# A change to a kernel

A Trainium2 kernel in Tile for eight cores. Each change is traced through the code before it is run; then its result is given, and at the end why.

## The inputs

From the reference program:

~~~python
kernel_name = 'mk_adj_resnorm_d4_adj_256_89f9fb'
~~~

The reference program's inputs, by name, type and shape, before any split over the cores:

~~~text
x: bfloat16 [16, 1024, 256]
adj: bfloat16 [16, 1024, 1024]
L0_gnn_W_q: bfloat16 [256, 256]
L0_gnn_W_k: bfloat16 [256, 256]
L0_gnn_W_v: bfloat16 [256, 256]
L0_gnn_W_e: bfloat16 [8, 1]
L0_gnn_W_o: bfloat16 [256, 256]
L1_gnn_gamma: bfloat16 [256]
L1_gnn_beta: bfloat16 [256]
L1_gnn_W_self: bfloat16 [256, 256]
L1_gnn_W_neigh: bfloat16 [256, 256]
L2_gnn_W_rel: bfloat16 [256, 256]
L2_gnn_b_rel: bfloat16 [256]
L2_gnn_W_root: bfloat16 [256, 256]
L2_gnn_ln_gamma: bfloat16 [256]
L2_gnn_ln_beta: bfloat16 [256]
L3_gnn_eps: bfloat16 [1]
L3_gnn_W1: bfloat16 [256, 512]
L3_gnn_b1: bfloat16 [512]
L3_gnn_W2: bfloat16 [512, 256]
L3_gnn_b2: bfloat16 [256]
~~~

## The kernel

This version passes the check below.

~~~python
from collections import deque
from contextlib import ExitStack
import concourse.bass as bass
from concourse import mybir
from concourse.masks import make_identity
from concourse.replica_groups import get_cc_xor_peer_info
BF = mybir.dt.bfloat16
F32 = mybir.dt.float32
I32 = mybir.dt.int32
ACT = mybir.ActivationFunctionType
ALU = mybir.AluOpType
PSUM = bass.MemoryType.PSUM
BIG = 1e30
EPS = 1e-5
SAFE = 1e25
NB, T, D, H, HD = 2, 8, 256, 8, 32
IB = 256
DVE_HEADS = ((), ())
def input_shard_spec():
    ax = ("core_a", "core_b", "hbm")
    return {"x": (ax, None, None), "adj": (ax, None, None)}
def kernel(tc, ins, outs):
    with ExitStack() as es:
        _body(tc, tc.nc, ins, outs, es)
def _body(tc, nc, ins, outs, es):
    nc.scalar.preload_act_table_set("natural_log_exp_and_others")
    const = es.enter_context(tc.tile_pool(name="const", bufs=1))
    sb = es.enter_context(tc.tile_pool(name="sb", bufs=2))
    small = es.enter_context(tc.tile_pool(name="small", bufs=4))
    ps_ = es.enter_context(tc.tile_pool(name="ps", bufs=1, space=PSUM))
    aside = []
    def slot(tag, bufs):
        own = {"y": "as", "xh": "ap", "aT": "ap", "w": "am", "a": "apT", "xx": "an"}.get(tag, tag + "_b")
        return {"tag": own, "bufs": 1} if aside else {"tag": tag, "bufs": bufs}
    def bank(shape, dt, tag="mm"):
        if aside:
            tag = "sc"
        return ps_.tile(shape, dt, name=tag, tag=tag, bufs={"sc": 5, "mm": 3}[tag])
    xnat = [const.tile([128, T, D], BF, name=f"x0_{b}") for b in range(NB)]
    nat = {}
    def load_x(b):
        nc.sync.dma_start(out=xnat[b][:], in_=ins["x"][b].rearrange("(p t) f -> p t f", t=T))
    def load_adj(b, c):
        nat[b, c] = sb.tile([128, 2, 1024], BF, name="nat", tag="nat", bufs=3)
        nc.sync.dma_start(out=nat[b, c][:], in_=ins["adj"][b].rearrange("(p t) j -> p t j", t=T)[:, 2 * c : 2 * c + 2, :])
    def load_w(name, kt, cols, eng, temp=False):
        w = sb.tile([128, kt, cols], BF, name="P", tag="P", bufs=8) if temp else const.tile([128, kt, cols], BF, name="w_" + name)
        eng.dma_start(out=w[:], in_=ins[name].rearrange("(k p) o -> p k o", p=128))
        return w
    load_x(0)
    we_b = const.tile([128, H], BF, name="we_b")
    nc.scalar.dma_start(out=we_b[:], in_=ins["L0_gnn_W_e"].rearrange("h o -> (o h)").partition_broadcast(128))
    wk, wq = (load_w("L0_gnn_W_" + c, 2, D, nc.scalar, True) for c in "kq")
    load_adj(0, 0)
    wv = load_w("L0_gnn_W_v", 2, D, nc.scalar, True)
    load_adj(0, 1)
    wo = load_w("L0_gnn_W_o", 2, D, nc.sync, True)
    load_adj(0, 2)
    warm = sb.tile([128, 512], BF, name="P", tag="P", bufs=8)
    ident = const.tile([128, 128], BF, name="ident")
    make_identity(nc, ident[:])
    pow2 = const.tile([128, H], F32, name="pow2")
    for h in range(H):
        nc.gpsimd.memset(pow2[:, h : h + 1], float(1 << h))
    eps_t = const.tile([128, 1], F32, name="eps_t")
    nc.gpsimd.memset(eps_t[:], EPS)
    vx = [const.tile([128, T, H, HD + 1], BF, name=f"vx{b}") for b in range(NB)]
    for b in range(NB):
        nc.gpsimd.memset(vx[b][:, :, :, HD : HD + 1], 1.0)
    wef = const.tile([128, H], F32, name="wef")
    neg = const.tile([128, H], F32, name="neg")
    sgn = const.tile([128, H], F32, name="sgn")
    mask = const.tile([128, 1], F32, name="mask")
    maski = const.tile([128, 1], I32, name="maski")
    diag = const.tile([128, H, 128], BF, name="diag")
    def edge_weights():
        nc.vector.tensor_copy(out=wef[:], in_=we_b[:])
        nc.vector.tensor_scalar(out=neg[:], in0=wef[:], scalar1=0.0, scalar2=None, op0=ALU.is_lt)
        nc.vector.tensor_scalar(out=sgn[:], in0=neg[:], scalar1=-2.0, scalar2=1.0, op0=ALU.mult, op1=ALU.add)
        nc.vector.tensor_tensor(out=neg[:], in0=neg[:], in1=pow2[:], op=ALU.mult)
        nc.vector.reduce_sum(out=mask[:], in_=neg[:], axis=mybir.AxisListType.X)
        nc.vector.tensor_copy(out=maski[:], in_=mask[:])
        nc.vector.tensor_tensor(out=wef[:], in0=wef[:], in1=sgn[:], op=ALU.mult)
        nc.vector.tensor_scalar(out=wef[:], in0=wef[:], scalar1=1e-20, scalar2=None, op0=ALU.max)
        nc.vector.tensor_tensor(out=wef[:], in0=wef[:], in1=sgn[:], op=ALU.mult)
        for h in range(H):
            nc.vector.tensor_scalar(out=diag[:, h, :], in0=ident[:], scalar1=wef[:, h : h + 1], scalar2=None, op0=ALU.mult)
    def signs(eng, heads):
        v = eng.value_load(maski[0:1, 0:1], min_val=0, max_val=255)
        return {h: eng.snap((v >> h) & 1, min_val=0, max_val=1) for h in heads}
    wT = {}
    def w_transpose(nm, w, eng, tag="sc"):
        ps = bank([128, 2, D], BF, tag)
        for kt in range(2):
            for ot in range(2):
                nc.tensor.transpose(ps[:, kt, ot * 128 : (ot + 1) * 128], w[:, ot, kt * 128 : (kt + 1) * 128], ident[:])
        wT[nm] = const.tile([128, 2, D], BF, name=f"wT{nm}")
        eng(out=wT[nm][:], in_=ps[:])
    adjT = [const.tile([128, T, 1024], BF, name=f"adjT{b}") for b in range(NB)]
    qT = [const.tile([128, 2, 1024], BF, name=f"qT{b}") for b in range(NB)]
    kT = [const.tile([128, 2, 1024], BF, name=f"kT{b}") for b in range(NB)]
    s_in = [const.tile([128, T], F32, name=f"s_in{b}") for b in range(NB)]
    s_out = [const.tile([128, T], F32, name=f"s_out{b}") for b in range(NB)]
    apn = {}
    for b in range(NB):
        nc.gpsimd.memset(s_out[b][:], 0.0)
    xT = [None] * NB
    def cp(e, out, in_):
        (nc.scalar.copy if e == "A" else nc.vector.tensor_copy)(out=out, in_=in_)
    def x_transpose(b, tag, e):
        xT[b] = sb.tile([128, 2, 1024], BF, name="xT", tag="xT", bufs=1)
        for f in range(2):
            ps = bank([128, 1024], BF, tag)
            for t in range(T):
                nc.tensor.transpose(ps[:, t * 128 : (t + 1) * 128], xnat[b][:, t, f * 128 : (f + 1) * 128], ident[:])
            cp(e[f], xT[b][:, f, :], ps[:])
    def proj(b, nm, hg, ih, tag, e):
        dst = (qT if nm == "q" else kT)[b]
        ps = bank([128, 512], F32, tag)
        sl = slice(ih * 512, (ih + 1) * 512)
        for k in range(2):
            nc.tensor.matmul(ps[:], wT[nm][:, k, hg * 128 : (hg + 1) * 128], xT[b][:, k, sl], start=(k == 0), stop=(k == 1))
        if nm == "k":
            cp(e, dst[:, hg, sl], ps[:])
        elif e == "A":
            nc.scalar.mul(out=dst[:, hg, sl], in_=ps[:], mul=HD**-0.5)
        else:
            nc.vector.tensor_scalar(out=dst[:, hg, sl], in0=ps[:], scalar1=HD**-0.5, scalar2=None, op0=ALU.mult)
    def vproj(b, j2, tag, e):
        ps = bank([128, 2, D], F32, tag)
        for u in range(2):
            for k in range(2):
                jt = j2 * 2 + u
                nc.tensor.matmul(ps[:, u, :], xT[b][:, k, jt * 128 : (jt + 1) * 128], wT["v"][:, k, :], start=(k == 0), stop=(k == 1))
        cp(e, vx[b][:, j2 * 2 : j2 * 2 + 2, :, 0:HD], ps[:].rearrange("p u (h d) -> p u h d", d=HD))
    def adj_T(b, c, u, tag, e):
        ps = bank([128, T, 128], BF, tag)
        for tj in range(T):
            nc.tensor.transpose(ps[:, tj, :], nat[b, c][:, u, bass.DynSlice(tj, 128, T)], ident[:])
        t = 2 * c + u
        cp(e, adjT[b][:, :, t * 128 : (t + 1) * 128], ps[:])
    def adj_mask(b, c, u, pool_an):
        if u == 0:
            apn[b, c] = sb.tile([128, 2, T, IB], BF, name="apn", tag="apn", bufs=2)
        src = adjT[b][:, :, (2 * c + u) * 128 : (2 * c + u + 1) * 128]
        us = slice(u * 128, (u + 1) * 128)
        m = sb.tile([128, T, 128], BF, name="msk", tag="msk", bufs=2)
        nc.vector.tensor_scalar(out=m[:], in0=src, scalar1=0.0, scalar2=-BIG, op0=ALU.is_equal, op1=ALU.mult)
        nc.vector.tensor_tensor(out=apn[b, c][:, 0, :, us], in0=src, in1=m[:], op=ALU.add)
        (nc.gpsimd if pool_an else nc.vector).tensor_tensor(out=apn[b, c][:, 1, :, us], in0=src, in1=m[:], op=ALU.subtract)
    def pool_sum(dst, src, n, length):
        t = sb.tile([128, 1024], F32, name="tree", tag="tree", bufs=1)
        v = t[:, 0 : n * length // 2].rearrange("p (n l) -> p n l", n=n)
        half = length // 2
        nc.gpsimd.tensor_tensor(out=v, in0=src[:, :, 0:half], in1=src[:, :, half:length], op=ALU.add)
        while half > 2:
            half //= 2
            nc.gpsimd.tensor_tensor(out=v[:, :, 0:half], in0=v[:, :, 0:half], in1=v[:, :, half : 2 * half], op=ALU.add)
        nc.gpsimd.tensor_tensor(out=dst, in0=v[:, :, 0], in1=v[:, :, 1], op=ALU.add)
    def degrees(b, c):
        pool_sum(s_in[b][:, 2 * c : 2 * c + 2], nat[b, c][:], 2, 1024)
        z = small.tile([128, T], F32, name="dg", tag="dg")
        pool_sum(z[:], adjT[b][:, :, c * 256 : (c + 1) * 256], T, 256)
        nc.gpsimd.tensor_tensor(out=s_out[b][:], in0=z[:], in1=s_out[b][:], op=ALU.add)
    def inv_sqrt(dst, sg, n):
        z = small.tile([128, n], F32, name="z", tag=f"z{n}")
        nc.vector.tensor_scalar(out=z[:], in0=dst, scalar1=0.0, scalar2=None, op0=ALU.is_equal)
        nc.vector.tensor_tensor(out=dst, in0=dst, in1=z[:], op=ALU.add)
        nc.vector.tensor_scalar(out=z[:], in0=z[:], scalar1=-sg, scalar2=sg, op0=ALU.mult, op1=ALU.add)
        yield
        nc.scalar.activation(out=dst, in_=dst, func=ACT.Ln)
        nc.scalar.activation(out=dst, in_=dst, func=ACT.Exp, scale=-0.5)
        yield
        nc.vector.tensor_tensor(out=dst, in0=dst, in1=z[:], op=ALU.mult)
    att = {}
    ones = const.tile([128, 1], BF, name="ones")
    nc.gpsimd.memset(ones[:], 1.0)
    flag = const.tile([1, 1], I32, name="flag")
    rs = const.tile([128, NB, 4, 2, 2, 4], F32, name="rs")
    def attention(b):
        pend = deque()
        def av(n):
            while len(pend) > n:
                ib, hg, jp, r, p, acc = pend.popleft()
                for u in range(2):
                    for it in range(2):
                        first = jp == 0 and u == 0 and r == 0 and it == 0
                        last = jp == 3 and u == 1 and r == 3 and it == 1
                        if first:
                            acc.append(bank([128, 2, 4, HD + 1], F32, "mm"))
                        nc.tensor.matmul(acc[0][:, it, r, :], p[:, u, it * 128 : (it + 1) * 128], vx[b][:, jp * 2 + u, hg * 4 + r, :],
                                         start=first, stop=last, skip_group_check=True)
                if jp == 3 and r == 3:
                    w = rs[:, b, ib, hg, :, :]
                    nc.vector.reciprocal(out=w, in_=acc[0][:, :, :, HD])
                    nc.vector.tensor_tensor(out=att[b, ib][:, :, hg * 128 : (hg + 1) * 128].rearrange("p t (h d) -> p t h d", d=HD),
                                            in0=acc[0][:, :, :, 0:HD], in1=w.unsqueeze(3).to_broadcast([128, 2, 4, HD]), op=ALU.mult)
        for ib in range(4):
            isl = slice(ib * IB, (ib + 1) * IB)
            att[b, ib] = sb.tile([128, 2, D], BF, name="att", tag="att", bufs=3)
            for hg in range(2):
                acc = []
                for jp in range(4):
                    j0 = jp * 2
                    lag = len(pend)
                    sc = [None] * 4
                    def bias(r, sel):
                        return apn[b, ib][:, bass.ds(sel[hg * 4 + r], 1), j0 : j0 + 2, :].rearrange("p o j i -> p (o j) i")
                    for r in range(4):
                        sc[r] = bank([128, 2, IB], F32, "sc")
                        if r not in DVE_HEADS[b]:
                            nc.tensor.matmul(sc[r][:], diag[:, hg * 4 + r, :], bias(r, sel_pe), start=True, stop=False, skip_group_check=True)
                        if r < 3:
                            lag -= 1
                            av(max(lag, 2))
                    for u in range(2):
                        for r in range(4):
                            nc.tensor.matmul(sc[r][:, u, :], kT[b][32 * r : 32 * r + 32, hg, (j0 + u) * 128 : (j0 + u + 1) * 128],
                                             qT[b][32 * r : 32 * r + 32, hg, isl], start=(u == 0 and r in DVE_HEADS[b]), stop=(u == 1),
                                             tile_position=(32 * r, 0), skip_group_check=True)
                    av(2)
                    for r in range(4):
                        h = hg * 4 + r
                        if r in DVE_HEADS[b]:
                            nc.vector.scalar_tensor_tensor(out=sc[r][:], in0=bias(r, sel_dve), scalar=wef[:, h : h + 1], in1=sc[r][:], op0=ALU.mult, op1=ALU.add)
                    for r in range(4):
                        p = sb.tile([128, 2, IB], BF, name="P", tag="P", bufs=8)
                        nc.scalar.activation(out=p[:], in_=sc[r][:], func=ACT.Exp)
                        pend.append((ib, hg, jp, r, p, acc))
                    yield
        av(0)
        yield
    def ln(y, xo, xh=None):
        n = 2 if xh is None else 4
        st = small.tile([128, 2, 6], F32, name="st", **slot("st", 4))
        mv = small.tile([128, 2, 2], F32, name="mv", **slot("mv", 4))
        ve = small.tile([128, 4], F32, name="ve", **slot("ve", 4))
        nmr = small.tile([128, 2], F32, name="nmr", **slot("nmr", 4))
        for u in range(2):
            nc.vector.bn_stats(out=st[:, u, :], in_=y[:, u, :])
            nc.vector.bn_aggr(out=mv[:, u, :], in_=st[:, u, :])
        nc.vector.tensor_scalar(out=ve[:, 0:2], in0=mv[:, :, 1], scalar1=EPS, scalar2=None, op0=ALU.add)
        if xh is not None:
            nc.vector.reciprocal(out=ve[:, 2:4], in_=ve[:, 0:2])
            nc.vector.tensor_tensor(out=ve[:, 2:4], in0=ve[:, 2:4], in1=mv[:, :, 1], op=ALU.mult)
            nc.vector.tensor_scalar(out=ve[:, 2:4], in0=ve[:, 2:4], scalar1=EPS, scalar2=None, op0=ALU.add)
        yield
        nc.scalar.activation(out=ve[:, 0:n], in_=ve[:, 0:n], func=ACT.Ln)
        nc.scalar.activation(out=ve[:, 0:n], in_=ve[:, 0:n], func=ACT.Exp, scale=-0.5)
        yield
        nc.vector.scalar_tensor_tensor(out=nmr[:], in0=mv[:, :, 0], scalar=-1.0, in1=ve[:, 0:2], op0=ALU.mult, op1=ALU.mult)
        for u in range(2):
            nc.vector.tensor_scalar(out=xo[:, u, :], in0=y[:, u, :], scalar1=ve[:, u : u + 1], scalar2=nmr[:, u : u + 1], op0=ALU.mult, op1=ALU.add)
        if xh is not None:
            for u in range(2):
                nc.vector.tensor_scalar(out=xh[:, u, :], in0=xo[:, u, :], scalar1=ve[:, 2 + u : 3 + u], scalar2=None, op0=ALU.mult)
    class Lazy(dict):
        def __init__(self, tag, shape, bufs):
            self.tag, self.shape, self.bufs = tag, shape, bufs
        def __missing__(self, b):
            self[b] = sb.tile(self.shape, BF, name=self.tag, tag=self.tag, bufs=self.bufs)
            return self[b]
    xs = Lazy("xs", [128, T, D], 2)
    hT = Lazy("hT", [128, 2, 1024], 2)
    us = [Lazy("us", [128, T, D], 3) for _ in range(2)]
    W = {}
    done = set()
    chains = []
    def start(ch):
        next(ch)
        if aside:
            for _ in ch:
                pass
        else:
            chains.append(ch)
    def tsl(c):
        return slice(2 * c, 2 * c + 2)
    def new(tag, dt, bufs):
        return sb.tile([128, 2, D], dt, name=tag, **slot(tag, bufs))
    def to_T(b, c, src, g, be, e):
        ps = bank([128, 2, 256], BF)
        for f in range(2):
            for u in range(2):
                nc.tensor.transpose(ps[:, f, u * 128 : (u + 1) * 128], src[:, u, f * 128 : (f + 1) * 128], ident[:])
        for f in range(2):
            dst = hT[b][:, f, c * 256 : (c + 1) * 256]
            if e == "A":
                nc.scalar.activation(out=dst, in_=ps[:, f, :], func=ACT.Identity, scale=g[:, f : f + 1], bias=be[:, f : f + 1])
            else:
                nc.vector.tensor_scalar(out=dst, in0=ps[:, f, :], scalar1=g[:, f : f + 1], scalar2=be[:, f : f + 1], op0=ALU.mult, op1=ALU.add)
    def weight_mm(ps, b, c, w, start=True, stop=True):
        for u in range(2):
            t = 2 * c + u
            for k in range(2):
                nc.tensor.matmul(ps[:, u, :], hT[b][:, k, t * 128 : (t + 1) * 128], w[:, k, :], start=start and k == 0, stop=stop and k == 1)
    def post(b, c, again=False):
        ps = bank([128, 2, 256], BF)
        for f in range(2):
            for u in range(2):
                nc.tensor.transpose(ps[:, f, u * 128 : (u + 1) * 128], att[b, c][:, u, f * 128 : (f + 1) * 128], ident[:])
        aT = sb.tile([128, 2, 256], BF, name="aT", **slot("aT", 2))
        nc.vector.tensor_copy(out=aT[:], in_=ps[:])
        isq = iter((1, 2)) if again else inv_sqrt(s_in[b][:, 2 * c : 2 * c + 2], 1.0, 2)
        next(isq)
        yield -0.3
        ps = bank([128, 2, D], F32)
        for u in range(2):
            for k in range(2):
                nc.tensor.matmul(ps[:, u, :], aT[:, k, u * 128 : (u + 1) * 128], wT["o"][:, k, :], start=(k == 0), stop=(k == 1))
        y, xh = new("y", F32, 3), new("xh", BF, 3)
        nc.vector.tensor_tensor(out=y[:], in0=ps[:], in1=xnat[b][:, tsl(c), :], op=ALU.add)
        next(isq)
        l = ln(y, xs[b][:, tsl(c), :], xh)
        next(l)
        yield -0.55
        yield -0.01
        next(l)
        next(isq, None)
        yield -0.05
        next(l, None)
        yield -0.05
        to_T(b, c, xh, W["g1"], W["be1"], "D")
        yield -0.3
        yield -0.01
        ps = bank([128, 2, D], F32)
        weight_mm(ps, b, c, W["wn"])
        for u in range(2):
            t = 2 * c + u
            nc.vector.tensor_scalar(out=us[0][b][:, t, :], in0=ps[:, u, :], scalar1=s_in[b][:, t : t + 1], scalar2=None, op0=ALU.mult)
        done.add(("post", b, c))
        yield -0.55
    def out_of_range():
        n = NB * 64
        ok = small.tile([128, n], F32, name="ok", tag="ok", bufs=1)
        cnt = small.tile([128, 1], F32, name="cnt", tag="cnt", bufs=1)
        cntb = small.tile([128, 1], BF, name="cntb", tag="cntb", bufs=1)
        r = rs[:].rearrange("p n a b c d -> p (n a b c d)")
        nc.vector.tensor_scalar(out=ok[:], in0=r, scalar1=1.0 / SAFE, scalar2=None, op0=ALU.is_ge)
        nc.vector.scalar_tensor_tensor(out=ok[:], in0=r, scalar=SAFE, in1=ok[:], op0=ALU.is_le, op1=ALU.mult)
        nc.vector.reduce_sum(out=cnt[:], in_=ok[:], axis=mybir.AxisListType.X)
        nc.vector.tensor_copy(out=cntb[:], in_=cnt[:])
        for _ in range(4):
            yield -0.01
        ps = bank([128, 1], F32)
        nc.tensor.matmul(ps[0:1, :], cntb[:], ones[:], start=True, stop=True)
        nc.vector.tensor_scalar(out=flag[:], in0=ps[0:1, :], scalar1=128.0 * n - 0.5, scalar2=None, op0=ALU.is_lt)
    def exact_attention(b, c):
        att[b, c] = new("att", BF, 1)
        for u in range(2):
            t = 2 * c + u
            an = sb.tile([128, 1024], BF, name="an", tag="an", bufs=1)
            nc.sync.dma_start(out=an[:], in_=ins["adj"][b].rearrange("(p t) j -> p t j", t=T)[:, t, :])
            av = an[:].rearrange("p (q j) -> p j q", j=T)
            m = sb.tile([128, T, 128], BF, name="am", tag="am", bufs=1)
            nc.vector.tensor_scalar(out=m[:], in0=av, scalar1=0.0, scalar2=-BIG, op0=ALU.is_equal, op1=ALU.mult)
            for h in range(H):
                hg, r = h // 4, h % 4
                sc = sb.tile([128, T, 128], F32, name="as", tag="as", bufs=1)
                for jh in range(2):
                    ps = bank([128, 4, 128], F32, "sc")
                    nc.tensor.matmul(ps[:], qT[b][32 * r : 32 * r + 32, hg, t * 128 : (t + 1) * 128], kT[b][32 * r : 32 * r + 32, hg, jh * 512 : (jh + 1) * 512],
                                     start=True, stop=True, tile_position=(32 * r, 0))
                    sl = slice(4 * jh, 4 * jh + 4)
                    nc.vector.scalar_tensor_tensor(out=sc[:, sl, :], in0=av[:, sl, :], scalar=wef[:, h : h + 1], in1=ps[:], op0=ALU.mult, op1=ALU.add)
                nc.vector.tensor_tensor(out=sc[:], in0=sc[:], in1=m[:], op=ALU.add)
                mx = small.tile([128, 2], F32, name="mx", tag="mx")
                nc.vector.reduce_max(out=mx[:, 0:1], in_=sc[:].rearrange("p a b -> p (a b)"), axis=mybir.AxisListType.X)
                nc.vector.tensor_scalar(out=mx[:, 0:1], in0=mx[:, 0:1], scalar1=-1.0, scalar2=None, op0=ALU.mult)
                p = sb.tile([128, T, 128], BF, name="ap", tag="ap", bufs=1)
                nc.scalar.activation(out=p[:], in_=sc[:], func=ACT.Exp, bias=mx[:, 0:1], accum_out=mx[:, 1:2])
                nc.vector.reciprocal(out=mx[:, 1:2], in_=mx[:, 1:2])
                ps = bank([128, T, 128], BF, "sc")
                for jt in range(T):
                    nc.tensor.transpose(ps[:, jt, :], p[:, jt, :], ident[:])
                pT = sb.tile([128, T, 128], BF, name="apT", tag="apT", bufs=1)
                nc.vector.tensor_copy(out=pT[:], in_=ps[:])
                ps = bank([128, HD], F32, "sc")
                for jt in range(T):
                    nc.tensor.matmul(ps[:], pT[:, jt, :], vx[b][:, jt, h, 0:HD], start=(jt == 0), stop=(jt == T - 1))
                nc.vector.tensor_scalar(out=att[b, c][:, u, h * HD : (h + 1) * HD], in0=ps[:], scalar1=mx[:, 1:2], scalar2=None, op0=ALU.mult)
    def guard():
        bad = nc.values_load(flag[0:1, 0:1], min_val=0, max_val=1)
        with tc.If(bad > 0, preferred_fallthrough_block=False):
            aside.append(1)
            us[0][0] = us[0][1]
            for b in range(NB):
                for c in range(4):
                    exact_attention(b, c)
                    for _ in post(b, c, True):
                        pass
                for layer in (layer1, layer2) + ((layer3,) if b == 0 else ()):
                    for _ in layer(b):
                        pass
            aside.pop()
    def chain1(b, c, ps, w):
        for u in range(2):
            t = 2 * c + u
            nc.vector.scalar_tensor_tensor(out=w[:, u, :], in0=ps[:, u, :], scalar=s_out[b][:, t : t + 1], in1=w[:, u, :], op0=ALU.mult, op1=ALU.add)
        yield
        yield
        a = new("a", F32, 2)
        nc.scalar.activation(out=a[:], in_=w[:], func=ACT.Abs)
        nc.scalar.activation(out=a[:], in_=a[:], func=ACT.Exp, scale=-1.0)
        yield
        nc.scalar.activation(out=a[:], in_=a[:], func=ACT.Ln, bias=1.0)
        nc.vector.scalar_tensor_tensor(out=w[:], in0=w[:], scalar=0.0, in1=xs[b][:, tsl(c), :], op0=ALU.max, op1=ALU.add)
        yield
        y, xh = new("y", F32, 3), new("xh", BF, 3)
        nc.vector.tensor_tensor(out=y[:], in0=w[:], in1=a[:], op=ALU.add)
        l = ln(y, xs[b][:, tsl(c), :], xh)
        next(l)
        yield
        yield
        next(l)
        yield
        next(l, None)
        for _ in range(5 if b else 1):
            yield
        to_T(b, c, xh, W["g2"], W["be2"], "A")
        yield
        yield
        ps = bank([128, 2, D], F32)
        weight_mm(ps, b, c, W["wrel"])
        nc.scalar.copy(out=us[1][b][:, tsl(c), :], in_=ps[:])
        done.add(("l1", b, c))
    def chain2(b, c, ps):
        y, xx = new("y", F32, 3), new("xx", BF, 2)
        nc.vector.tensor_scalar(out=xx[:], in0=xs[b][:, tsl(c), :], scalar1=2.0, scalar2=None, op0=ALU.mult)
        nc.vector.scalar_tensor_tensor(out=y[:], in0=ps[:], scalar=0.0, in1=xx[:], op0=ALU.max, op1=ALU.add)
        l = ln(y, xs[b][:, tsl(c), :])
        next(l)
        yield
        yield
        next(l)
        yield
        next(l, None)
        done.add(("l2", b, c))
    def chain3(b, c, ps):
        y = new("y", F32, 3)
        nc.vector.tensor_tensor(out=y[:], in0=ps[:], in1=xs[b][:, tsl(c), :], op=ALU.add)
        l = ln(y, us[1][b][:, tsl(c), :])
        next(l)
        yield
        yield
        next(l)
        yield
        next(l, None)
        done.add(("l3", b, c))
        if b and ("l3", b, c ^ 1) in done:
            gather(b, [c & 2, c | 1])
    def all_done(*key):
        return all(key + (c,) in done for c in range(4))
    def layer1(b):
        ws = {}
        def product(c):
            ws[c] = new("w", F32, 4)
            ps = bank([128, 2, D], F32)
            weight_mm(ps, b, c, W["wsum"])
            nc.scalar.copy(out=ws[c][:], in_=ps[:])
        if not aside:
            for c in range(3):
                while ("post", b, c) not in done:
                    yield 0
                product(c)
                yield 0.55
        while not all_done("post", b):
            yield 0
        for c in range(4):
            if c not in ws:
                product(c)
                yield 0.55
            ps = bank([128, 2, D], F32)
            for u in range(2):
                t = 2 * c + u
                for jt in range(T):
                    nc.tensor.matmul(ps[:, u, :], adjT[b][:, jt, t * 128 : (t + 1) * 128], us[0][b][:, jt, :], start=(jt == 0), stop=(jt == T - 1))
                if u == 1:
                    start(chain1(b, c, ps, ws[c]))
                yield 1.05
    def layer2(b):
        for c in range(4):
            ps = bank([128, 2, D], F32)
            for u in range(2):
                t = 2 * c + u
                nc.tensor.matmul(ps[:, u, :], one_row[:], W["brel"][:], start=True, stop=False)
                for k in range(2):
                    nc.tensor.matmul(ps[:, u, :], hT[b][:, k, t * 128 : (t + 1) * 128], W["wroot"][:, k, :], start=False, stop=False)
                for jt in range(T):
                    nc.tensor.matmul(ps[:, u, :], adjT[b][:, jt, t * 128 : (t + 1) * 128], us[1][b][:, jt, :], start=False, stop=(jt == T - 1))
                if u == 1:
                    start(chain2(b, c, ps))
                yield 1.45
    hid, h3s = {}, {}
    def layer3(b):
        x3 = xs[b]
        if not aside:
            h3s[b] = sb.tile([128, 2, 1024], BF, name="h3", tag="xT", bufs=1)
        h3 = h3s[b]
        def agg(ih, f):
            ps = bank([128, 512], F32)
            for jt in range(T):
                nc.tensor.matmul(ps[:], x3[:, jt, f * 128 : (f + 1) * 128], adjT[b][:, jt, ih * 512 : (ih + 1) * 512], start=(jt == 0), stop=False)
                if jt == 3:
                    yield 1.05
            for u in range(4):
                nc.tensor.matmul(ps[:, u * 128 : (u + 1) * 128], x3[:, ih * 4 + u, f * 128 : (f + 1) * 128], W["eident"][:], start=False, stop=(u == 3))
            cp("AD"[f], h3[:, f, ih * 512 : (ih + 1) * 512], ps[:])
            yield 1.35
        def hidden(ih, m):
            if m == 0 and not aside:
                hid[0] = sb.tile([128, 4, 512], BF, name="hid", tag="hid", bufs=1)
            isl = slice(ih * 512, (ih + 1) * 512)
            ps = bank([128, 512], F32)
            for k in range(2):
                nc.tensor.matmul(ps[:], W["w1"][:, k, m * 128 : (m + 1) * 128], h3[:, k, isl], start=(k == 0), stop=(k == 1))
            if m % 2 == 0:
                nc.scalar.activation(out=hid[0][:, m, :], in_=ps[:], func=ACT.Relu, bias=W["b1"][:, m : m + 1])
            else:
                nc.vector.tensor_scalar(out=hid[0][:, m, :], in0=ps[:], scalar1=W["b1"][:, m : m + 1], scalar2=0.0, op0=ALU.add, op1=ALU.max)
        def final(c):
            ps = bank([128, 2, D], F32)
            for u in range(2):
                nc.tensor.matmul(ps[:, u, :], one_row[:], W["b2"][:], start=True, stop=False)
                for m in range(4):
                    nc.tensor.matmul(ps[:, u, :], hid[0][:, m, ((2 * c + u) % 4) * 128 : ((2 * c + u) % 4 + 1) * 128], W["w2"][:, m, :], start=False, stop=(m == 3))
            start(chain3(b, c, ps))
        for args in ((0, 0), (0, 1), (1, 0)):
            yield from agg(*args)
        for m in range(4):
            hidden(0, m)
            yield 0.55
        for c in range(2):
            final(c)
            yield 1.3
        yield from agg(1, 1)
        for m in range(4):
            hidden(1, m)
            yield 0.55
        for c in range(2, 4):
            final(c)
            yield 1.3
    def layers(b):
        if b == 0:
            while not all_done("post", b):
                yield 0
            isq = inv_sqrt(s_out[b][:], -1.0, T)
            next(isq)
            yield -0.05
            next(isq)
            yield -0.05
            next(isq, None)
        yield from layer1(b)
        while not all_done("l1", b):
            yield 0
        done.add(("start2", b))
        yield from layer2(b)
        while not (all_done("l2", b) and (b == 0 or all_done("l3", 0))):
            yield 0
        if b:
            guard()
            gather(0, [0, 1, 2, 3])
        yield from layer3(b)
    dst = outs[0].rearrange("(r b) (p t) f -> b r p t f", b=NB, t=T)
    land = nc.dram_tensor("land", [NB, 4, 8, 128, 2 * D], BF)
    E = mybir.EngineType
    cc = es.enter_context(tc.collective(replica_groups=[list(range(8))], shared_outs=[land[:]], sems=8))
    entered = []
    def gather(b, cs):
        own = slice(2 * cs[0], 2 * cs[-1] + 2)
        for arm in tc.SwitchCoreId([E.Pool, E.SP], n=128):
            rank = arm.logical % 8
            if rank:
                to = get_cc_xor_peer_info(arm.logical, rank)
                for c in cs:
                    cc.remote_dma(land[b, c, rank], us[1][b][:, tsl(c), :].rearrange("p t f -> p (t f)"), remote_sem=cc.sems[4 * b + c],
                                  pid=to.peer_pid, routing_id=to.peer_routing_id, dma_engine_mask=to.peer_dma_mask)
            else:
                nc.sync.dma_start(out=dst[b][0, :, own, :], in_=us[1][b][:, own, :])
                if not entered:
                    cc.wait_entry_barrier(synchronizes=[land[:]])
                inc = sum(bin(get_cc_xor_peer_info(arm.logical + r, r).peer_dma_mask).count("1") for r in range(1, 8))
                for c in cs:
                    cc.wait_inc(cc.sems[4 * b + c], inc, acquire=[land[b, c]])
                    nc.sync.dma_start(out=dst[b][1:8, :, tsl(c), :], in_=land[b, c, 1:8].rearrange("r p (t f) -> r p t f", f=D))
        entered.append(1)
    one_row = const.tile([128, 128], BF, name="one_row")
    def load_rest():
        load_x(1)
        W["wn"], W["ws"] = load_w("L1_gnn_W_neigh", 2, D, nc.gpsimd), load_w("L1_gnn_W_self", 2, D, nc.gpsimd)
        def load_vec(name, kt):
            v = const.tile([128, kt], BF, name="v_" + name)
            nc.gpsimd.dma_start(out=v[:], in_=ins[name].rearrange("(k p) -> p k", p=128))
            vf = const.tile([128, kt], F32, name="vf_" + name)
            nc.gpsimd.tensor_copy(out=vf[:], in_=v[:])
            return vf
        W["g1"], W["be1"] = load_vec("L1_gnn_gamma", 2), load_vec("L1_gnn_beta", 2)
        W["wsum"] = const.tile([128, 2, D], BF, name="wsum")
        nc.gpsimd.tensor_tensor(out=W["wsum"][:], in0=W["ws"][:], in1=W["wn"][:], op=ALU.add)
        W["wrel"], W["wroot"] = load_w("L2_gnn_W_rel", 2, D, nc.gpsimd), load_w("L2_gnn_W_root", 2, D, nc.gpsimd)
        W["w1"], W["w2"] = load_w("L3_gnn_W1", 2, 512, nc.gpsimd), load_w("L3_gnn_W2", 4, D, nc.gpsimd)
        W["g2"], W["be2"] = load_vec("L2_gnn_ln_gamma", 2), load_vec("L2_gnn_ln_beta", 2)
        W["b1"] = load_vec("L3_gnn_b1", 4)
        for key, name in (("b2", "L3_gnn_b2"), ("brel", "L2_gnn_b_rel")):
            W[key] = const.tile([128, D], BF, name=key)
            nc.gpsimd.memset(W[key][:], 0.0)
            nc.gpsimd.dma_start(out=W[key][0:1, :], in_=ins[name][:].unsqueeze(0))
        nc.gpsimd.memset(one_row[:], 0.0)
        nc.gpsimd.memset(one_row[0:1, :], 1.0)
        epsb = const.tile([128, 1], BF, name="epsb")
        nc.gpsimd.dma_start(out=epsb[:], in_=ins["L3_gnn_eps"][:].partition_broadcast(128))
        eps1 = const.tile([128, 1], F32, name="eps1")
        nc.gpsimd.tensor_scalar(out=eps1[:], in0=epsb[:], scalar1=1.0, scalar2=None, op0=ALU.add)
        W["eident"] = const.tile([128, 128], BF, name="eident")
        nc.gpsimd.tensor_scalar(out=W["eident"][:], in0=ident[:], scalar1=eps1[:], scalar2=None, op0=ALU.mult)
    E = mybir.EngineType
    order = ExitStack()
    order.enter_context(tc.manual_schedule(engines={E.PE, E.Activation, E.DVE, E.Pool}))
    nc.vector.memset(warm[:], 0.0)
    for _ in range(11):
        ps = bank([128, 512], F32, "mm")
        nc.tensor.matmul(ps[:], warm[:, 0:128], warm[:], start=True, stop=True)
    edge_weights()
    x_transpose(0, "sc", "DD")
    for u in range(2):
        adj_T(0, 0, u, "sc", "A")
    for u in range(2):
        adj_mask(0, 0, u, False)
    w_transpose("k", wk, nc.scalar.copy, "mm")
    w_transpose("q", wq, nc.scalar.copy, "mm")
    proj(0, "k", 0, 0, "mm", "A")
    proj(0, "q", 0, 0, "mm", "A")
    w_transpose("v", wv, nc.scalar.copy, "mm")
    sel_pe = signs(nc.tensor, range(H))
    dve_h = set(DVE_HEADS[0]) | set(DVE_HEADS[1])
    sel_dve = signs(nc.vector, [h for h in range(H) if h % 4 in dve_h]) if dve_h else {}
    degrees(0, 0)
    load_rest()
    load_adj(0, 3)
    def after(step, gen):
        while state["step"] < step:
            yield 0
        yield from gen
    def unit(cost, fn, *a):
        fn(*a)
        yield cost
    def prep_chunk(b, c):
        for u in range(2):
            adj_T(b, c, u, "mm", "D")
            yield 0.55
            adj_mask(b, c, u, b == 1 and c > 0)
            if u:
                degrees(b, c)
                n = 4 * b + c + 3
                if n < 8:
                    load_adj(n // 4, n % 4)
            yield 0.05
    def rest0():
        for a in (("v", 0), ("k", 0, 1), ("v", 1), ("k", 1, 0), ("q", 1, 0), ("v", 2), ("v", 3), ("k", 1, 1)):
            if a[0] == "v":
                yield from unit(0.55, vproj, 0, a[1], "mm", "D")
            else:
                yield from unit(0.55, proj, 0, *a, "mm", "D")
        yield from unit(0.55, proj, 0, "q", 0, 1, "mm", "D")
        yield from unit(0.55, proj, 0, "q", 1, 1, "mm", "D")
        yield from unit(0.3, w_transpose, "o", wo, nc.vector.tensor_copy, "mm")
    def prep_x1():
        yield from unit(1.05, x_transpose, 1, "mm", "DD")
        for nm in "kq":
            for hg in range(2):
                for ih in range(2):
                    yield from unit(0.55, proj, 1, nm, hg, ih, "mm", "D")
        for j2 in range(4):
            yield from unit(0.55, vproj, 1, j2, "mm", "D")
    state = {"step": 0}
    tasks = [after(8 * (4 * b + c - 1), prep_chunk(b, c)) for b in range(NB) for c in range(4) if b + c]
    tasks.insert(0, rest0())
    tasks += [after(8 * (4 * b + c + 1) + 2, post(b, c)) for b in range(NB) for c in range(4)]
    tasks += [after(6, prep_x1()), layers(0)]
    def tick(budget):
        for ch in list(chains):
            if next(ch, "end") == "end":
                chains.remove(ch)
        left = budget
        for t in list(tasks):
            while left > 0:
                c = next(t, None)
                if c is None:
                    tasks.remove(t)
                    break
                left -= abs(c)
                if c <= 0:
                    break
        return left
    credit = 0.5
    for b in range(NB):
        for g, _ in enumerate(attention(b)):
            state["step"] = 32 * b + min(g + 1, 32)
            credit = min(credit + (1.25 if state["step"] <= 7 else (0.7, 1.3)[b]), 1.6)
            credit = tick(credit)
    state["step"] = 100
    for _ in inv_sqrt(s_out[1][:], -1.0, T):
        pass
    order.close()
    with tc.manual_schedule(engines={E.PE}):
        low = tasks[-1]
        top = layers(1)
        tasks.insert(0, out_of_range())
        tasks.append(top)
        n = 0
        while tasks or chains:
            n += ("start2", 1) in done
            if all_done("post", 1):
                head = low if n % 3 else top
                tasks.sort(key=lambda t: t is not head)
            tick(0.5)
~~~

## The check

Each version is built for the chip and then run in the instruction-level simulator with its race detector on. The run must end, and the outputs must be finite and agree with the reference within bounds. A version can fail by a data race, a semaphore race, a deadlock, NaN or inf, wrong values, a read of memory that it has not written, or a refusal by the build. The simulator fills memory that was never written with NaN and refuses most reads of bytes that still belong to an earlier tile. Tile gives a tile its slot at its first write; tiles of one tag take their slots in the order in which the code first writes them, while other ready work may be reordered; a deadlock over slots is found when the kernel is built.

## Change 1, to the kernel above

~~~diff
--- before.py
+++ after.py
@@ -288,6 +288,10 @@
                 nc.scalar.activation(out=dst, in_=ps[:, f, :], func=ACT.Identity, scale=g[:, f : f + 1], bias=be[:, f : f + 1])
             else:
                 nc.vector.tensor_scalar(out=dst, in0=ps[:, f, :], scalar1=g[:, f : f + 1], scalar2=be[:, f : f + 1], op0=ALU.mult, op1=ALU.add)
+    def busy(n):
+        ps = bank([128, 512], F32, "sc")
+        for _ in range(n):
+            nc.tensor.matmul(ps[:], ident[:], adjT[0][:, 0, 0:512], start=True, stop=True)
     def weight_mm(ps, b, c, w, start=True, stop=True):
         for u in range(2):
             t = 2 * c + u
@@ -319,9 +323,14 @@
         yield -0.05
         next(l, None)
         yield -0.05
+        last = (b, c) == (NB - 1, 3) and not again
+        if last:
+            busy(7)
         to_T(b, c, xh, W["g1"], W["be1"], "D")
         yield -0.3
         yield -0.01
+        if last:
+            busy(4)
         ps = bank([128, 2, D], F32)
         weight_mm(ps, b, c, W["wn"])
         for u in range(2):
@@ -446,8 +455,10 @@
         yield
         next(l, None)
         done.add(("l3", b, c))
-        if b and ("l3", b, c ^ 1) in done:
-            gather(b, [c & 2, c | 1])
+        if b and c > 1:
+            gather(b, [c])
+        elif b and c:
+            gather(b, [0, 1])
     def all_done(*key):
         return all(key + (c,) in done for c in range(4))
     def layer1(b):
@@ -506,17 +517,18 @@
                 nc.tensor.matmul(ps[:, u * 128 : (u + 1) * 128], x3[:, ih * 4 + u, f * 128 : (f + 1) * 128], W["eident"][:], start=False, stop=(u == 3))
             cp("AD"[f], h3[:, f, ih * 512 : (ih + 1) * 512], ps[:])
             yield 1.35
-        def hidden(ih, m):
+        def hidden(ih, m, half=None):
             if m == 0 and not aside:
                 hid[0] = sb.tile([128, 4, 512], BF, name="hid", tag="hid", bufs=1)
-            isl = slice(ih * 512, (ih + 1) * 512)
-            ps = bank([128, 512], F32)
+            lo, n = (0, 512) if half is None else (256 * half, 256)
+            isl = slice(ih * 512 + lo, ih * 512 + lo + n)
+            ps = bank([128, n], F32)
             for k in range(2):
                 nc.tensor.matmul(ps[:], W["w1"][:, k, m * 128 : (m + 1) * 128], h3[:, k, isl], start=(k == 0), stop=(k == 1))
             if m % 2 == 0:
-                nc.scalar.activation(out=hid[0][:, m, :], in_=ps[:], func=ACT.Relu, bias=W["b1"][:, m : m + 1])
+                nc.scalar.activation(out=hid[0][:, m, lo : lo + n], in_=ps[:], func=ACT.Relu, bias=W["b1"][:, m : m + 1])
             else:
-                nc.vector.tensor_scalar(out=hid[0][:, m, :], in0=ps[:], scalar1=W["b1"][:, m : m + 1], scalar2=0.0, op0=ALU.add, op1=ALU.max)
+                nc.vector.tensor_scalar(out=hid[0][:, m, lo : lo + n], in0=ps[:], scalar1=W["b1"][:, m : m + 1], scalar2=0.0, op0=ALU.add, op1=ALU.max)
         def final(c):
             ps = bank([128, 2, D], F32)
             for u in range(2):
@@ -533,11 +545,26 @@
             final(c)
             yield 1.3
         yield from agg(1, 1)
-        for m in range(4):
-            hidden(1, m)
-            yield 0.55
-        for c in range(2, 4):
-            final(c)
+        if b == 0:
+            for m in range(4):
+                hidden(1, m)
+                yield 0.55
+            for c in range(2, 4):
+                final(c)
+                yield 1.3
+        else:
+            for m in range(4):
+                hidden(1, m, 0)
+                yield 0.3
+            for m in range(2):
+                hidden(1, m, 1)
+                yield 0.3
+            final(2)
+            yield 1.3
+            for m in range(2, 4):
+                hidden(1, m, 1)
+                yield 0.3
+            final(3)
             yield 1.3
     def layers(b):
         if b == 0:
~~~

### Trace

**Step 1. The hunks, in order.**
- New `busy(n)`: one PSUM tile of tag "sc", [128,512] F32, one bank. It takes n matmuls with `ident` stationary and `adjT[0][:, 0, 0:512]` moving.
- `post`: for (b,c) = (1,3) and not `again`, `busy(7)` before `to_T` and `busy(4)` before the `wn` product.
- `chain3`: for b = 1, `gather(b, [c])` at c = 2 and c = 3, and `gather(b, [0, 1])` at c = 1. Semaphores 4..7 and `land[1, c]`.
- `hidden`: new parameter `half`. `lo, n` select 256 of 512 columns of `hid[0][:, m, :]` and 256 columns of `h3`; the PSUM tile (tag "mm") is [128, n].
- End of `layer3`: for b = 0 as before. For b = 1 the order is hidden half 0 (m 0..3), half 1 (m 0,1), `final(2)`, half 1 (m 2,3), `final(3)`.

**Step 2. `busy`: operands and banks.** The tile is 512 × 4 = 2048 bytes, exactly one bank. `ident` is [128,128] BF, written by `make_identity`. `adjT[0][:, 0, 0:512]` covers chunks 0 and 1 of batch 0, which `adj_T(0, 0..1, u)` wrote through `cp(e, adjT[b][:, :, t * 128 : (t + 1) * 128], ps[:])`. `adjT` lives in the bufs=1 `const` pool, so the bytes stay its own. Each matmul has `start=True, stop=True` and simply overwrites.

**Step 3. Can an unread "sc" tile hold its slot for ever?** A tile is released after all its accessors, and these are only PE matmuls. The task for post(1,3) is `after(8 * (4 * b + c + 1) + 2, ...)`, that is step 66. Attention stops at 32 + 32 = 64, so it starts only after `state["step"] = 100`. The five "sc" banks then belong to attention tiles whose Exp reads are already traced. No later writer is needed to free them, so neither `busy` call can block. In the aside call `again` is True and `last` is False.

**Step 4. `gather` per chunk: indices.** For `cs=[2]`, `own = slice(4, 6)`; for [3] it is 6:8; for [0,1] it is 0:4. Together they cover 0..7 once. `land[1, c, rank]` and `cc.sems[4 * b + c]` depend on c alone, so sems 4,5,6,7 are each sent to once and waited on once, with the same `inc`. No semaphore is shared between two chunks, so no wait can be met by another chunk's increments.

**Step 5. Is chunk 0 finished when c = 1 gathers [0, 1]?** `final(0)` starts its chain before `final(1)`. `tick` steps `for ch in list(chains)` in list order and both have equal yields, so chain 0 has traced its `ln` write of `us[1][1][:, 0:2, :]` by the time chain 1 ends. The DMA reads are traced after both writes and Tile orders them. In the aside path `layer3` runs only for b == 0, so no gather lands inside the `If`.

**Step 6. Can the extra switch deadlock the cores?** Within an arm set, the Pool sends wait only for that core's own DVE results. SP then waits in `wait_inc` for the peers' sends of the same chunk. All eight cores trace the same order: gather(0), then (1,[0,1]), (1,[2]), (1,[3]). A core's send of chunk 2 needs PE, ACT and DVE work, none of which uses SP at that point, since all loads are long past. `wait_entry_barrier` still belongs to the first call, `gather(0, ...)`, which precedes `layer3(1)`. No cycle of waits appears.

**Step 7. `hidden`: shapes.** For `half=0`: `lo, n = 0, 256`, `isl` = 512:768 for ih = 1. For `half=1`: `lo = 256`, `isl` = 768:1024. `ps` is [128,256] F32, 1024 bytes padded to a bank. The moving operand is 256 columns, and the output slice `hid[0][:, m, lo : lo + n]` is 256 wide, so shapes agree. The bias `W["b1"][:, m : m + 1]` is unchanged.

**Step 8. `hidden`: which tile is `hid[0]` on each trip for b = 1, ih = 1?** The head of the function still reads `if m == 0 and not aside:` and then `hid[0] = sb.tile([128, 4, 512], BF, name="hid", tag="hid", bufs=1)`. The test says nothing of `half`.
- `hidden(1, 0, 0)`: m is 0, so a new tile, say H1. It writes H1[:, 0, 0:256].
- `hidden(1, 1, 0)`, `(1, 2, 0)`, `(1, 3, 0)`: write H1[:, 1..3, 0:256].
- `hidden(1, 0, 1)`: m is 0 again, so `hid[0]` becomes a second tile, H2. It writes H2[:, 0, 256:512].
- `hidden(1, 1, 1)`: writes H2[:, 1, 256:512].

Is `aside` set, which would skip the allocation? No: the list is popped at the end of `guard()`, before `yield from layer3(b)` for b = 1.

**Step 9. What does `final(2)` read?** Its stationary operand is `hid[0][:, m, ((2 * c + u) % 4) * 128 : ((2 * c + u) % 4 + 1) * 128]`. With c = 2: u = 0 gives (4 % 4) = 0, columns 0:128; u = 1 gives 1, columns 128:256. For m = 0..3 these are H2[:, m, 0:256]. No instruction writes columns 0:256 of H2, before or after. The values meant went to H1, which nobody reads.

**Step 10. Does sharing the slot rescue the read?** Tag "hid" has bufs=1, so H2 takes H1's slot at its first write, once H1's four writers are done. The bytes of columns 0:256 physically still hold H1's correct numbers. They belong to the earlier tile, however, and the simulator refuses this read of them. So this is not wrong values or NaN, but a refused read. It does not depend on any schedule, since no writer of those bytes under H2 exists.

**Step 11. Could the build stop first with a slot deadlock?** H1's release depends only on its ACT and DVE writers, which depend on `h3` and `W["w1"]`. H2's first write follows that release, and `final(2)` follows on PE. There is no cycle.

**Step 12. Remaining places.** `hidden(1, 2..3, 1)` fills H2[:, 2..3, 256:512], m being 2 and 3, so no third tile. `final(3)` reads columns 256:512 for m 0..3, all written in H2, and is sound. The b = 0 branch calls `hidden` with `half=None` and one m = 0 trip per ih, as before.

**Step 13. Weighing.** `busy`, the gather grouping and the PSUM shapes hold. The one certain fault is the second allocation of `hid` at `hidden(1, 0, 1)`, which leaves `final(2)` reading columns 0:256 of a tile that never received them. The forecast is a refused read of an earlier tile's bytes at `final(2)` of batch 1.

Verdict before the run: it reads memory that it has not written, or goes out of bounds (chance of passing: 3 in 100).

### Result

The version read memory that it had not written, or went out of bounds.

~~~text
concourse.bass_interp.WorkerFailure: Worker process crashed during simulation: 1 (exit code 1), 2 (exit code 1), 3 (exit code 1), 4 (exit code 1), 5 (exit code 1), 6 (exit code 1), 7 (exit code 1), 8 (exit code 1)
Worker 1 raised RuntimeError: Attempt to read data for sbuf tensor hid_12094 (id: 1352) accessed memory that's potentially conflicting with
- hid_12077 (line 522, id: 1351)
~~~

## Trying a fix

Steps 8 to 10 already found this fault. The message's hid_12094 (id 1352) is the tile H2 of step 8, taken again at `hidden(1, 0, 1)`, and hid_12077 (id 1351) is H1, whose bytes `final(2)` asks for. A repair allocates only on the first half's trip.

~~~diff
--- before.py
+++ after.py
@@ -519,5 +519,5 @@
             yield 1.35
         def hidden(ih, m, half=None):
-            if m == 0 and not aside:
+            if m == 0 and not half and not aside:
                 hid[0] = sb.tile([128, 4, 512], BF, name="hid", tag="hid", bufs=1)
             lo, n = (0, 512) if half is None else (256 * half, 256)
~~~

`not half` is true for None and 0, so batch 0 and the first half still allocate, while `hidden(1, 0, 1)` keeps H1. `final(2)` then reads columns 0:256 and `final(3)` columns 256:512 of one tile, all eight pieces written. No space is added. The remaining risk is a second fault in the three gathers of batch 1 or in `busy`, which the early stop may have hidden; their semaphores and slices appear disjoint. Chance of passing: 88 in 100.

The patched version passed the check.

The run confirms that with one `hid` tile for both halves the check passes, though the patched version was not run on a chip. The patch cures the fault: the tile that `final(2)` reads is the one that half 0 wrote. It gives up no part of the change and adds no ordering beyond what the reads and writes of that one tile need. `busy` and the regrouped gathers passed along with it, but no run tested them alone.

## Why change 1 failed

The deciding rule is the one stated with the check: most reads of bytes that still belong to an earlier tile are refused, here the one of `final(2)`. With `tag="hid", bufs=1`, a new tile takes the same slot but inherits none of the old tile's contents.

Before the change each `ih` had one m = 0 trip, and each trip filled all 512 columns of its m, so every read found its columns written under the current tile.

On a chip the slot's bytes would still be the first tile's results, and H2's first write waits for H1's release, which covers its writers. No other tile uses tag "hid" in between, so likely only the checker objects (not run).

The trace in hindsight. The verdict before the run was right, and steps 8 to 10 decided it.

Step 6 is false in "SP then waits in `wait_inc` for the peers' sends": by default `wait_inc` executes nothing and holds no engine; later accesses to `land[b, c]` wait, here the `nc.sync.dma_start` that follows. Only the rank 0 arm makes that call; the other arms only send. The conclusion of the step still stands.

The first result shows that the build ended without a slot deadlock, as step 11 said. The patched version keeps `busy` and the per-chunk gathers and passes, which agrees with the conclusions of steps 2 to 6 in the simulator. Nothing rested on left-out lines.

To carry over. When a loop that allocates its tile on the first index is split into several passes over that index, check which tile each pass writes, and that each later read finds its columns written under the tile that it names. Where the passes fill one tile together, only the first may allocate it.
